# Moving the w3 weight transpose from TensorE and PSUM to scaled fp16 blocks turned by DMA, with the first pair's router moved to the common groups

A Trainium2 kernel in raw Bass, reviewed for correctness before it was run.

## The reference

~~~python
import numpy as np
import jax
import jax.numpy as jnp
def _softmax(x, axis=-1):
    return jax.nn.softmax(x, axis=axis)
def _gelu(x):
    return jax.nn.gelu(x, approximate=True)
def _silu(x):
    return jax.nn.silu(x)
def _sigmoid(x):
    return jax.nn.sigmoid(x)
def _layernorm(x, axis=-1, eps=1e-05):
    m = jnp.mean(x, axis=axis, keepdims=True)
    v = jnp.var(x, axis=axis, keepdims=True)
    return (x - m) / jnp.sqrt(v + eps)
def _scatter_add(tgt, idx, src, axis=0):
    return tgt.at[idx].add(src)
def _segment_sum(src, seg, n):
    return jax.ops.segment_sum(src, seg, n)
kernel_name = 'mk_flamingo_gated_d1_seqx_r2_16b317'
def setup_inputs(seed: int=0):
    np.random.seed(seed)
    _w = jnp.asarray
    def _rec_inputs():
        import jax
        import jax.numpy as jnp
        _rk = jax.random.key(seed)
        x = -0.0003929 + 0.9999 * jax.random.normal(jax.random.fold_in(_rk, 1), (16, 256, 1024), jnp.float32)
        _lenS = 256 - jax.random.randint(jax.random.fold_in(_rk, 7), (16,), 0, max(1, 256 // 4) + 1, jnp.int32)
        _lenS2 = 256 - jax.random.randint(jax.random.fold_in(_rk, 8), (16,), 0, max(1, 256 // 4) + 1, jnp.int32)
        _ctx_1024P = jax.random.normal(jax.random.fold_in(_rk, 11), (16, 16, 512), jnp.float32)
        _ctx_1024c = jax.random.dirichlet(jax.random.fold_in(_rk, 511), 0.3 * jnp.ones((16,), jnp.float32), (16, 256))
        _ctx_1024t = jnp.einsum('bsk,bkd->bsd', _ctx_1024c, _ctx_1024P)
        _ctx_1024t = _ctx_1024t * jax.lax.rsqrt(jnp.mean(jnp.square(_ctx_1024t)) + 1e-12) * 0.953939
        ctx_1024 = 4.13588e-05 + 0.999923 * (_ctx_1024t + 0.3 * jax.random.normal(jax.random.fold_in(_rk, 611), (16, 256, 512), jnp.float32))
        _validS = jnp.arange(256)[None, :] < _lenS[:, None]
        _validS2 = jnp.arange(256)[None, :] < _lenS2[:, None]
        _causal = jnp.tril(jnp.ones((256, 256), dtype=bool))
        mask_Bx1x2048_ff1 = jnp.where(jnp.ones((16, 1, 1024), dtype=bool), 1.0, 0.0).astype(jnp.float32)
        mask_Bx1x1024_ff1 = jnp.where(jnp.ones((16, 1, 512), dtype=bool), 1.0, 0.0).astype(jnp.float32)
        _g = jax.random.normal(jax.random.fold_in(_rk, 9001), (2, 1), jnp.float32)
        _g = jnp.sign(_g) * jnp.maximum(jnp.abs(_g), 1.0) + (_g == 0) * 1.0
        g_xattn = _g[0]
        g_ffn = _g[1]
        return (x, ctx_1024, mask_Bx1x2048_ff1, mask_Bx1x1024_ff1, g_xattn, g_ffn)
    x, ctx_1024, mask_Bx1x2048_ff1, mask_Bx1x1024_ff1, g_xattn, g_ffn = _rec_inputs()
    def _L0_xattn_setup():
        import jax, jax.numpy as jnp
        import numpy as np
        B, E, COND, TX, TY, H = (16, 256, 256, 1024, 512, 8)
        D = E // H
        SCALE = float(E // H ** 0.5)
        EPS = 1e-05
        def _ws(w):
            m = w.mean(axis=1, keepdims=True)
            v = w.var(axis=1, keepdims=True)
            return (w - m) * jax.lax.rsqrt(v + EPS)
        def _conv(x, w, b, mask):
            out = jnp.einsum('oc,bct->bot', _ws(w), x) + b[None, :, None]
            return out * mask
        key = jax.random.key(seed)
        ks = jax.random.split(key, 12)
        inp = {'x': jax.random.normal(ks[0], (B, E, TX), jnp.float32), 'y': jax.random.normal(ks[1], (B, COND, TY), jnp.float32), 'mask': jnp.ones((B, 1, TX), jnp.float32), 'mask_cond': jnp.ones((B, 1, TY), jnp.float32), 'wq': jax.random.normal(ks[2], (E, COND), jnp.float32) * 0.02, 'bq': jnp.zeros((E,), jnp.float32), 'wk': jax.random.normal(ks[3], (E, COND), jnp.float32) * 0.02, 'bk': jnp.zeros((E,), jnp.float32), 'wv': jax.random.normal(ks[4], (E, E), jnp.float32) * 0.02, 'bv': jnp.zeros((E,), jnp.float32), 'wo': jax.random.normal(ks[5], (E, E), jnp.float32) * 0.02, 'bo': jnp.zeros((E,), jnp.float32), 'gamma': jnp.ones((E,), jnp.float32), 'beta': jnp.zeros((E,), jnp.float32)}
        return inp
    _L0_xattn_all = _L0_xattn_setup()
    _L0_xattn_in = {k: v for k, v in _L0_xattn_all.items() if k in ('wq', 'bq', 'wk', 'bk', 'wv', 'bv', 'wo', 'bo', 'gamma', 'beta')}
    del _L0_xattn_all
    def _L0_ffn_setup():
        import jax, jax.numpy as jnp
        import numpy as np
        TOP_K = 2
        key = jax.random.key(seed)
        ks = jax.random.split(key, 5)
        B, S, D, INTER, E = (4, 1024, 1024, 1024, 8)
        x = jax.random.normal(ks[0], (B, S, D), dtype=jnp.float32)
        w1 = jax.random.normal(ks[1], (INTER, D), dtype=jnp.float32) * (1.0 / np.sqrt(D))
        w3 = jax.random.normal(ks[2], (INTER, INTER), dtype=jnp.float32) * (1.0 / np.sqrt(INTER))
        w2 = jax.random.normal(ks[3], (D, INTER), dtype=jnp.float32) * (1.0 / np.sqrt(INTER))
        wr = jax.random.normal(ks[4], (E, D), dtype=jnp.float32) * (1.0 / np.sqrt(D))
        return {'x': x, 'w1': w1, 'w3': w3, 'w2': w2, 'wr': wr}
    _L0_ffn_all = _L0_ffn_setup()
    _L0_ffn_in = {k: v for k, v in _L0_ffn_all.items() if k in ('w1', 'w3', 'w2', 'wr')}
    del _L0_ffn_all
    return {'x': x, 'ctx_1024': ctx_1024, 'mask_Bx1x2048_ff1': mask_Bx1x2048_ff1, 'mask_Bx1x1024_ff1': mask_Bx1x1024_ff1, 'g_xattn': g_xattn, 'g_ffn': g_ffn, 'L0_xattn_wq': _L0_xattn_in['wq'], 'L0_xattn_bq': _L0_xattn_in['bq'], 'L0_xattn_wk': _L0_xattn_in['wk'], 'L0_xattn_bk': _L0_xattn_in['bk'], 'L0_xattn_wv': _L0_xattn_in['wv'], 'L0_xattn_bv': _L0_xattn_in['bv'], 'L0_xattn_wo': _L0_xattn_in['wo'], 'L0_xattn_bo': _L0_xattn_in['bo'], 'L0_xattn_gamma': _L0_xattn_in['gamma'], 'L0_xattn_beta': _L0_xattn_in['beta'], 'L0_ffn_w1': _L0_ffn_in['w1'], 'L0_ffn_w3': _L0_ffn_in['w3'], 'L0_ffn_w2': _L0_ffn_in['w2'], 'L0_ffn_wr': _L0_ffn_in['wr']}
def reference(x, ctx_1024, mask_Bx1x2048_ff1, mask_Bx1x1024_ff1, g_xattn, g_ffn, L0_xattn_wq, L0_xattn_bq, L0_xattn_wk, L0_xattn_bk, L0_xattn_wv, L0_xattn_bv, L0_xattn_wo, L0_xattn_bo, L0_xattn_gamma, L0_xattn_beta, L0_ffn_w1, L0_ffn_w3, L0_ffn_w2, L0_ffn_wr):
    import jax
    import jax.numpy as jnp
    def _L0_xattn_ref(x, y, mask, mask_cond, wq, bq, wk, bk, wv, bv, wo, bo, gamma, beta):
        import jax, jax.numpy as jnp
        import numpy as np
        B, E, COND, TX, TY, H = (16, 256, 256, 1024, 512, 8)
        D = E // H
        SCALE = float(E // H ** 0.5)
        EPS = 1e-05
        def _ws(w):
            m = w.mean(axis=1, keepdims=True)
            v = w.var(axis=1, keepdims=True)
            return (w - m) * jax.lax.rsqrt(v + EPS)
        def _conv(x, w, b, mask):
            out = jnp.einsum('oc,bct->bot', _ws(w), x) + b[None, :, None]
            return out * mask
        q = _conv(y, wq, bq, mask_cond)
        k = _conv(y, wk, bk, mask_cond)
        v = _conv(x, wv, bv, mask)
        split = lambda t: t.reshape(t.shape[0], H, D, t.shape[-1])
        q, k, v = (split(q), split(k), split(v))
        scores = jax.nn.softmax(jnp.einsum('bhdt,bhet->bhde', q, k) / SCALE, axis=-1)
        out = jnp.einsum('bhde,bhet->bhdt', scores, v)
        out = out.reshape(out.shape[0], E, -1)
        out = _conv(out, wo, bo, mask) + x
        mu = out.mean(axis=1, keepdims=True)
        var = out.var(axis=1, keepdims=True)
        out = (out - mu) * jax.lax.rsqrt(var + EPS) * gamma[None, :, None] + beta[None, :, None]
        return out * mask
    def _L0_ffn_ref(x, w1, w3, w2, wr):
        import jax, jax.numpy as jnp
        import numpy as np
        TOP_K = 2
        B, S, D = x.shape
        xr = x.reshape(-1, D)
        route_probs = jax.nn.softmax(xr @ wr.T, axis=-1)
        routes_k, indices_k = jax.lax.top_k(route_probs, TOP_K)
        gates = routes_k / jnp.sum(routes_k, axis=-1, keepdims=True)
        h = jax.nn.silu(xr @ w1.T)
        h = jax.nn.silu(h @ w3.T)
        h = h @ w2.T
        out = jnp.zeros_like(xr)
        for k in range(TOP_K):
            out = out.at[indices_k[:, k]].add(gates[:, k:k + 1] * h)
        return out.reshape(B, S, D)
    x = x + jnp.tanh(g_xattn[0]) * _L0_xattn_ref(_layernorm(x, axis=-1), ctx_1024, mask_Bx1x2048_ff1, mask_Bx1x1024_ff1, L0_xattn_wq, L0_xattn_bq, L0_xattn_wk, L0_xattn_bk, L0_xattn_wv, L0_xattn_bv, L0_xattn_wo, L0_xattn_bo, L0_xattn_gamma, L0_xattn_beta)
    x = x + jnp.tanh(g_ffn[0]) * _L0_ffn_ref(_layernorm(x, axis=-1), L0_ffn_w1, L0_ffn_w3, L0_ffn_w2, L0_ffn_wr)
    return x
_drawn_inputs = setup_inputs
def setup_inputs(seed=0):
    import zlib
    import numpy as np
    out = dict(_drawn_inputs(seed))
    spreads = {'L0_xattn_bq': (0.0, 0.8),
     'L0_xattn_bk': (0.0, 0.8),
     'L0_xattn_bv': (0.0, 0.8),
     'L0_xattn_bo': (0.0, 0.8),
     'L0_xattn_gamma': (1.0, 0.2),
     'L0_xattn_beta': (0.0, 0.399)}
    factors = {}
    for name, (base, spread) in spreads.items():
        noise = np.random.default_rng([zlib.crc32(name.encode()), seed]).standard_normal(out[name].shape)
        drawn = base * np.exp(spread * noise) if base else spread * noise
        out[name] = jnp.asarray(drawn.astype(out[name].dtype))
    for name, factor in factors.items():
        out[name] = (out[name] * factor).astype(out[name].dtype)
    return out
~~~

## The kernel before

This version passed the check below.

Parts that the change does not touch are left out, as marked.

~~~python
from contextlib import ExitStack
import concourse.bass as bass
from concourse import mybir
ALU = mybir.AluOpType
ACT = mybir.ActivationFunctionType
AX = mybir.AxisListType
F32 = mybir.dt.float32
F16 = mybir.dt.float16
BF16 = mybir.dt.bfloat16
I32 = mybir.dt.int32
U32 = mybir.dt.uint32
RMAX = bass.bass_isa.ReduceOp.max
P = 128
NB = 16
S = 256
T = 1024
TC = 512
HD = 32
NE = 8
CH = S // P
TT = T // P
CT = TC // P
PAIRS = NB // 2
TOK = 2 * S
FT = T // P
KT = TOK // P
GROUPS = FT + 2 * KT
STAGES = 15
EPS = 1e-5
SCORE = 1.0 / float(S // 8 ** 0.5)
XS = 1024.0
WS = 1024.0
TS = 64.0
MS = 8.0
SMALL = 16 * 15
W1_TR = range(3, 7)
ROUTER_FIRST = (7, 8, 9)
ROUTER = (1, 2, 3)
H1S = 2.0 ** -16
H2S = 2.0 ** -16
def build(nc, a, out):
    ctx = ExitStack()
    def sb(name, shape, dt=F32):
        return ctx.enter_context(nc.sbuf_tensor(name, shape, dt))
    def sem(name):
        return ctx.enter_context(nc.semaphore(name))
    def need(eng, s, count):
        if isinstance(count, int) and count <= 0:
            return
        eng.wait_ge(s, count)
    def w3_banks(g, middle=False):
        if middle:
            return range(18, 20) if g == 0 else ()
        return range(16, 18) if g == 0 else range(18 + 2 * g, 20 + 2 * g) if g < FT - 1 else ()
    def first_pair(j):
        return isinstance(j, int) and j == 0
    with ctx:
        w1b = sb("w1b", [P, FT, 2, T], F16)
        w3b = sb("w3b", [P, FT, 2, T], F16)
        w1_hi, w1_lo, w3_hi, w3_lo = w1b[:, :, 0], w1b[:, :, 1], w3b[:, :, 0], w3b[:, :, 1]
        w1f, w3f = (w[:, :, :, :].rearrange("p k a t -> p (k a t)").bitcast(F32) for w in (w1b, w3b))
        w1n, w3n = (w.rearrange("p (k f c) -> p k f c", k=FT, f=FT) for w in (w1f, w3f))
        w2t = w1f.rearrange("p (t n) -> p t n", t=FT)
        xt_hi = sb("xt_hi", [P, TT, TOK], F16)
        xt_lo = sb("xt_lo", [P, TT, TOK], F16)
        h1_hi = sb("h1_hi", [P, FT, TOK], F16)
        h1_lo = sb("h1_lo", [P, FT, TOK], F16)
        xbuf = sb("xbuf", [P, 2, 2, CH, T], F32)
        xa = [xbuf[:, 0, b] for b in range(2)]
        xs = [xbuf[:, 1, b] for b in range(2)]
        w2st = xbuf[:, :, :, :, :].rearrange("p a b c t -> p (a b c) t")
        x_hi = sb("x_hi", [P, 2, CH, T], F16)
        x_lo = sb("x_lo", [P, 2, CH, T], F16)
        mrow = sb("mrow", [P, 2, T])
        tok_hi = [x_hi[:, b] for b in range(2)]
        tok_lo = [mrow[:, b, :].bitcast(F16).rearrange("p (c t) -> p c t", c=CH) for b in range(2)]
        ya = [x_lo[:, b].rearrange("p c t -> p (c t)").bitcast(F32).rearrange("p (c t) -> p c t", c=CH)
              for b in range(2)]
        y_hi = [x_hi[:, b, 0, :].rearrange("p (c t) -> p c t", c=CH) for b in range(2)]
        y_lo = [x_hi[:, b, 1, :].rearrange("p (c t) -> p c t", c=CH) for b in range(2)]
        ub = sb("ub", [P, 2, 2048])
        qk = [ub[:, b, :].rearrange("p (t n) -> p t n", t=CT) for b in range(2)]
        u = [ub[:, b, :].rearrange("p (t n) -> p t n", t=TT) for b in range(2)]
        mtmp = sb("mtmp", [P, TC])
        act_t = sb("act_t", [P, 2, TOK])
        bv_b = act_t[:, 1, S:2 * S].rearrange("p (c n) -> p c n", c=CH)
        h2_hi = sb("h2_hi", [P, 3, TOK], F16)
        h2_lo = sb("h2_lo", [P, 3, TOK], F16)
        sblk = sb("sblk", [P, 2, CH, P])
        t1_hi = sb("t1_hi", [P, CH, S], F16)
        t1_lo = sb("t1_lo", [P, CH, S], F16)
        m_hi = sb("m_hi", [P, 2, CH, S], F16)
        m_lo = sb("m_lo", [P, 2, CH, S], F16)
        cb = sb("cb", [P, 2, S])
        bo_b = sb("bo_b", [P, S])
        qkb_b = sb("qkb_b", [P, 2 * S])
        wqk_hi = sb("wqk_hi", [P, CH, 2 * S], F16)
        wqk_lo = sb("wqk_lo", [P, CH, 2 * S], F16)
        wo_t = sb("wo_t", [P, CH, S])
        wv_hi = sb("wv_hi", [P, CH, S], F16)
        wv_lo = sb("wv_lo", [P, CH, S], F16)
        bv_hi = sb("bv_hi", [P, CH, P], F16)
# ... lines 103 to 141 left out
        e2t = sb("e2t", [P, KT, NE])
        gts = sb("gts", [P, KT, 2 * NE], F16)
        acs = qkb_b[:, 0:FT * NE].rearrange("p (f n) -> p f n", f=FT)
        wrs = x_hi[0:NE, 0].rearrange("p c t -> p (c t)").bitcast(F32)
        out8 = x_lo[0:NE, 0].rearrange("p c t -> p (c t)").bitcast(F32)
        bank = [ctx.enter_context(nc.psum_tensor(f"bank{n}", [P, 512], F32)) for n in range(8)]
        att = bank[0:4]
        fbk = bank[4:6]
        rbk, abk = bank[6], bank[7]
        wbk = bank[4:8]
        x_in = [sem(f"x_in{b}") for b in range(2)]
        out_done = [sem(f"out_done{b}") for b in range(2)]
        mrow_in = [sem(f"mrow_in{b}") for b in range(2)]
        tok_in = [sem(f"tok_in{b}") for b in range(2)]
        y_in = [sem(f"y_in{b}") for b in range(2)]
        names = """w1a_in w1b_in w3a_in w3b_in small_in
            ident_set s_zero sc_zero w_rows w_max w_all w_clamp w_bits w_scale w_tr w_hi w_lo wr_tr wr_hi wr_lo
            ws_stat ws_mv ws_var ws_rstd ws_coef ws_norm ws_tr ws_copy ws_lo
            mask_tr mask_copy mask_sq tg_set gcol_set bias_set fs_part fs_set
            mcur_set ln1_stat ln1_mv ln1_var ln1_rstd ln1_coef xs_ready xhi_ready xlo_ready mtmp_step xpre_ready
            y_max y_all y_clamp y_bits y_scale y_hi_set y_split
            qk_mm qk_evac q_ready sc_mm sm_copy sm_max sm_sub sm_exp sm_sum sm_rec s_ready
            wv_hi_set wv_lo_set bv_hi_set bv_lo_set cb_scale t1_mm t1_high t1_evac mt_mm mt_hi mt_lo cb_mm cb_evac
# ... lines 165 to 195 left out
        def _(sp):
            def load_x(j):
                for b in range(2):
                    need(sp, out_done[b], 16 * j)
                    need(sp, sm["xs2_ready"], 2 * j + b - 1)
                    sp.dma_start(xa[b], xd[2 * j + b]).then_inc(x_in[b], 16)
            def load_y(j, b):
                need(sp, sm["e_mm"], TT * (2 * j + b - 1))
                sp.dma_start(ya[b], yd[2 * j + b]).then_inc(y_in[b], 16)
            def load_mask(j, b):
                need(sp, tok_in[b], 64 * j)
                q = 2 * j + b
                sp.dma_start(mrow[:, b, :], a["mask"][q, 0, :].partition_broadcast(P)).then_inc(mrow_in[b], 16)
            def store(j):
                for b in range(2):
                    q = 2 * j + b
                    need(sp, sm["x2_ready"], 4 * q + 4)
                    sp.dma_start(od[q], xa[b]).then_inc(out_done[b], 16)
            def tokens(j):
                for b in range(2):
                    q = 2 * j + b
                    sp.wait_ge(sm["tok_lo_set"], q + 1)
                    for x, xt in ((tok_hi, xt_hi), (tok_lo, xt_lo)):
                        for c in range(CH):
                            at = slice(S * b + P * c, S * b + P * c + P)
                            sp.dma_start(xt[:, :, at], x[b][:, c, :], transpose=True).then_inc(tok_in[b], 16)
            def pair(j, last=False):
                load_x(j)
                if not last:
                    for b in range(2):
                        load_y(j + 1, b)
                store(j)
                tokens(j)
                if not last:
                    for b in range(2):
                        load_mask(j + 1, b)
            load_x(0)
            for dst, src in smalls[8:]:
                sp.dma_start(dst, src).then_inc(sm["small_in"], 16)
            for b in range(2):
                sp.dma_start(ya[b], yd[b]).then_inc(y_in[b], 16)
            for b in range(2):
                load_mask(0, b)
            sp.wait_ge(sm["small_in"], SMALL)
            for w, dst in (("w1", w1n), ("w3", w3n)):
                for k in range(FT):
                    sp.dma_start(dst[:, k], a[w].rearrange("(f p) (k c) -> k p f c", p=P, c=P)[k])\
                        .then_inc(sm[w + "ab"[k // 4] + "_in"], 16)
            for b in range(2):
                load_y(1, b)
# ... lines 246 to 251 left out
            for b in range(2):
                sp.wait_ge(out_done[b], 16 * PAIRS)
                sp.wait_ge(tok_in[b], 64 * PAIRS)
            sp.dma_start(w2st, a["w2"].rearrange("(f p) d -> p f d", p=P)).then_inc(sm["w2_in"], 16)
            sp.dma_start(wrs, out[0, 0:NE, :]).then_inc(sm["row_in"], 16)
            sp.wait_ge(sm["fin_ready"], 2)
            sp.dma_start(out[0, 0:NE, :], out8).then_inc(sm["fin_out"], 16)
            sp.wait_ge(sm["fin_out"], 16)
        @block.gpsimd
        def _(pool):
# ... lines 262 to 269 left out
            pool.iota(iot[:, :], pattern=[[1, NE]], base=0, channel_multiplier=0,
                      allow_small_or_imprecise_dtypes=True).then_inc(sm["s_zero"], 1)
            pool.wait_ge(sm["s_zero"], 1)
            pool.affine_select(out=ident[:, :], in_=ident[:, :], compare_op=ALU.not_equal, fill=1.0,
                               base=0, pattern=[[-1, P]], channel_multiplier=1).then_inc(sm["ident_set"], 1)
            def coefs(q, mvt, cot, n, eps, scale, what, used, mask=None):
                s_mv, s_var, s_rstd, s_coef = (sm[what + x] for x in ("_mv", "_var", "_rstd", "_coef"))
                pool.wait_ge(s_mv, q + 1)
# ... lines 278 to 292 left out
            def largest(n, k):
                pool.wait_ge(sm["w_max"], n + 1)
                pool.partition_all_reduce(sc[:, k, 1:2], sc[:, k, 0:1], P, RMAX).then_inc(sm["w_all"], 1)
            def y_largest(j, n):
                pool.wait_ge(sm["y_max"], 2 * j + 2)
# ... lines 298 to 307 left out
            def add_beta(j, b, c):
                q = 2 * j + b
                for n in (2 * c, 2 * c + 1):
# ... lines 311 to 321 left out
                    pool.tensor_tensor(xa[b][:, c, h], xa[b][:, c, h], mtmp[:, :], ALU.add)\
                        .then_inc(sm["mtmp_step" if n < 3 else "xpre_ready"], 1)
            def attention(j, s, jn=None):
                if s == 1 and first_pair(j):
# ... lines 326 to 370 left out
        def _(pe):
            def prepare():
# ... lines 373 to 381 left out
                for n in range(3):
                    for r in range(4):
                        w, o, c = (r // 2, r % 2, n) if n < 2 else (3, r % 2, r // 2)
                        last = pe.transpose(att[n][:, P * r:P * r + P], ws[:, 2 * w + o, P * c:P * c + P], ident[:, :])
                    last.then_inc(sm["ws_tr"], 1)
                pe.wait_ge(sm["ws_copy"], 3)
                pe.wait_ge(sm["ws_lo"], 2)
                pe.wait_ge(sm["wv_lo_set"], 1)
                pe.wait_ge(sm["bv_lo_set"], 1)
            def weight(i):
                src, n = (w1n, w3n)[i // 16], i % 16
                if i == 0:
                    pe.wait_ge(sm["mask_copy"], 1)
                    pe.wait_ge(sm["wr_lo"], 1)
                if n == 0:
                    for half in "ab":
                        pe.wait_ge(sm[f"w{1 + 2 * (i // 16)}{half}_in"], 64)
                need(pe, sm["w_lo"], i - 3 if i < 16 else i - 1)
                bk = wbk[i % 4] if i < 16 else wbk[2 + i % 2]
                for r in range(4):
                    last = pe.transpose(bk[:, P * r:P * r + P], src[:, n // 2, 4 * (n % 2) + r, :], ident[:, :])
                last.then_inc(sm["w_tr"], 1)
            def project(q, b, t):
                if t == 0:
                    pe.wait_ge(sm["y_split"], q + 1)
                if b == 0:
                    need(pe, sm["x2_ready"], 4 * q - 3 + t)
                elif t == 2:
                    pe.wait_ge(sm["sm_copy"], q)
# ... lines 411 to 491 left out
            def ffn(j, g, d):
# ... lines 493 to 495 left out
                if d == 0 and g == 0:
                    need(pe, sm["z_used"], GROUPS * j - 1)
                if d == 0 and g >= 1:
                    need(pe, sm["z_used"], GROUPS * j + g - 1)
                if g < FT:
                    if g == 0 and d == 0:
                        for b in range(2):
                            pe.wait_ge(tok_in[b], 64 * (j + 1))
                    f = slice(P * g, P * g + P)
                    parts = ((w1_hi[:, d, f], xt_hi[:, d, :]), (w1_hi[:, d, f], xt_lo[:, d, :]),
                             (w1_lo[:, d, f], xt_hi[:, d, :]))
                else:
                    if g == FT:
                        pe.wait_ge(sm["h_lo"], GROUPS * j + d + 1)
                    k, f = (g - FT) // 2, slice(TOK * (g % 2), TOK * (g % 2) + TOK)
                    tok = slice(P * k, P * k + P)
                    parts = ((h1_hi[:, d, tok], w3_hi[:, d, f]), (h1_hi[:, d, tok], w3_lo[:, d, f]),
                             (h1_lo[:, d, tok], w3_hi[:, d, f]))
                for n, (left, right) in enumerate(parts):
                    mm = pe.matmul(bk[:, :], left, right, start=d == 0 and n == 0, stop=d == FT - 1 and n == 2)
                if d == FT - 1:
                    mm.then_inc(sm["z_mm"], 1)
# ... lines 518 to 524 left out
            def gated_sum(j, g):
# ... lines 526 to 530 left out
                for m in range(4):
                    blk = 4 * (g % 2) + m
                    for n, h in enumerate((h2_hi, h2_lo)):
                        mm = pe.matmul(abk[:, 16 * blk:16 * blk + 16], h[:, g % 3, P * m:P * m + P], gts[:, k, :],
                                       start=g == FT and m == 0 and n == 0, stop=g == GROUPS - 1 and m == 3 and n == 1,
                                       skip_group_check=True)
                mm.then_inc(sm["acc_mm"], 1)
            def value_out(n):
                k, h = n // 2, n % 2
                if n == 0:
                    pe.wait_ge(sm["w2_in"], 16)
                need(pe, sm["w2_copy"], n - 3)
                for r in range(4):
                    mm = pe.transpose(att[n % 4][:, P * r:P * r + P], w2st[:, 4 * h + r, P * k:P * k + P], ident[:, :])
                mm.then_inc(sm["w2_tr"], 1)
            def group(j, g, ja=None, w3=False):
                for d in range(FT):
                    if w3 and d in (0, FT // 2):
                        for i in w3_banks(g, d > 0):
                            weight(i)
                    if ja is not None:
                        attention(ja, g - 1, d)
                    ffn(j, g, d)
                if g == (ROUTER_FIRST if w3 else ROUTER)[0]:
                    if w3:
                        pe.wait_ge(sm["w_lo"], 32)
                    router(j)
                if g >= FT + 2:
                    gated_sum(j, g - 2)
                if g == 1 and not first_pair(j):
                    gated_sum(j - 1, GROUPS - 1)
            def result(ks):
                for h in range(2):
                    for k in ks:
                        mm = pe.matmul(att[h][0:NE, :], acs[:, k, :], w2t[:, k, 512 * h:512 * h + 512],
                                       start=k == 0, stop=k == FT - 1)
                    if k == FT - 1:
                        mm.then_inc(sm["fin_mm"], 1)
            prepare()
            for s in range(STAGES):
                if s in W1_TR:
                    for i in range(4):
                        weight(4 * (s - W1_TR[0]) + i)
                for d in range(FT):
                    attention(0, s, d)
            pe.wait_ge(sm["w_lo"], 16)
            group(0, 0, w3=True)
            for g in range(1, GROUPS + 1):
                group(0, g, 1, w3=True)
            with pe.Fori(0, PAIRS - 2) as i:
                for g in range(1, GROUPS + 1):
                    group(i + 1, g, i + 2)
            for g in range(1, GROUPS):
                group(PAIRS - 1, g)
                if FT - 1 <= g < GROUPS - 1:
                    value_out(2 * (g - FT + 1))
                    value_out(2 * (g - FT + 1) + 1)
            gated_sum(PAIRS - 1, GROUPS - 2)
# ... lines 589 to 595 left out
        def _(act):
# ... lines 597 to 602 left out
            for dst, src in smalls[:8]:
                act.dma_start(dst, src).then_inc(sm["small_in"], 16)
            for b in range(2):
                normed(b, b, co, sm["ln1_coef"], sm["xs_ready"])
# ... lines 607 to 612 left out
            for n in range(3):
                act.wait_ge(sm["ws_tr"], n + 1)
                if n < 2:
                    act.activation(wqk_hi[:, n, :], att[n][:, :], ACT.Copy, scale=WS).then_inc(sm["ws_copy"], 1)
                else:
                    act.activation(wo_t[:, :, :], att[n][:, :].rearrange("p (c n) -> p c n", c=CH), ACT.Copy)\
                        .then_inc(sm["ws_copy"], 1)
            act.wait_ge(sm["ws_norm"], 8)
            act.activation(wv_hi[:, :, :], ws[:, 4:6, :], ACT.Copy, scale=WS).then_inc(sm["wv_hi_set"], 1)
            act.wait_ge(sm["w_scale"], 1)
            act.wait_ge(sm["bias_set"], 1)
            act.activation(bv_hi[:, :, :], bv_b[:, :, :], ACT.Copy, scale=sc[:, 3, 2:3]).then_inc(sm["bv_hi_set"], 1)
            act.wait_ge(sm["wr_tr"], 1)
            act.activation(wr_t[:, :, 0:NE], fbk[1][:, 0:FT * NE].rearrange("p (d n) -> p d n", d=FT), ACT.Copy,
                           scale=sc[:, 2, 2:3]).then_inc(sm["wr_hi"], 1)
            def weight(i):
                dst, n, k = (w1_hi, w3_hi)[i // 16], i % 16, i // 16
                if n == 0:
                    act.wait_ge(sm["w_scale"], 2 + k)
                act.wait_ge(sm["w_tr"], 2 * (i // 2) + 2)
                bk = wbk[i % 4] if i < 16 else wbk[2 + i % 2]
                act.activation(dst[:, n // 2, 512 * (n % 2):512 * (n % 2) + 512], bk[:, :], ACT.Copy,
                               scale=sc[:, k, 2:3]).then_inc(sm["w_hi"], 1)
            def y_high(j, b):
                act.wait_ge(sm["y_scale"], j + 1)
                need(act, tok_in[b], 64 * j)
                act.activation(y_hi[b], ya[b], ACT.Copy, scale=ysc[:, 1, b:b + 1]).then_inc(sm["y_hi_set"], 1)
            def attention(j, s):
                if s in (0, 2):
                    b, q = s // 2, 2 * j + s // 2
                    for t in range(CT):
                        act.wait_ge(sm["qk_evac"], CT * q + t + 1)
                        act.activation(qk[b][:, t, 0:S], qk[b][:, t, 0:S], ACT.Copy, scale=mcc[:, b, t:t + 1])\
                            .then_inc(sm["q_ready"], 1)
                if s in (1, 3):
                    q = 2 * j + s // 2
                    act.wait_ge(sm["sm_sub"], q + 1)
                    act.activation(dg[:, :, :], dg[:, :, :], ACT.Exp, scale=SCORE).then_inc(sm["sm_exp"], 1)
                if s in (4, 5):
                    b, q = s - 4, 2 * j + s - 4
# ... lines 653 to 656 left out
                    act.wait_ge(sm["cb_mm"], q + 1)
                    act.activation(cb[:, b, :], att[3][:, 0:S], ACT.Copy, scale=fs[:, 4:5]).then_inc(sm["cb_evac"], 1)
                if s in (3, 4):
                    q = 2 * j + s - 3
                    act.wait_ge(sm["t1_mm"], q + 1)
                    act.activation(t1_hi[:, :, :], att[3][:, :].rearrange("p (c n) -> p c n", c=CH), ACT.Copy,
                                   scale=TS).then_inc(sm["t1_high"], 1)
                if s in (8, 9):
                    b, q = s - 8, 2 * j + s - 8
                    act.wait_ge(sm["cn_coef"], q + 1)
                    for t in range(TT):
                        act.activation(u[b][:, t, :], u[b][:, t, :], ACT.Identity, bias=coc[:, 3, t:t + 1],
                                       scale=coc[:, 2, t:t + 1]).then_inc(sm["v_ready"], 1)
                if s in (10, 11):
                    b, q = s - 10, 2 * j + s - 10
                    normed(q, b, co2, sm["ln2_coef"], sm["xs2_ready"])
                    act.wait_ge(sm["xs2_ready"], q + 1)
                    act.activation(tok_hi[b], xs[b], ACT.Copy).then_inc(sm["tok_hi_set"], 1)
            def attention_late(j, s, jn=None):
                if s in (13, 14) and jn is not None:
# ... lines 677 to 679 left out
            def ffn(j, g):
                first = g < FT
                act.wait_ge(sm["z_mm"], GROUPS * j + g + 1)
                act.activation(act_t[:, g % 2, :], fbk[g % 2][:, :], ACT.Tanh,
                               scale=fs[:, 0:1] if first else fs[:, 1:2]).then_inc(sm["th_ready"], 1)
                if g >= FT + 3:
                    act.wait_ge(sm["acc_mm"], 8 * j + g - FT - 2)
                act.wait_ge(sm["z_used"], GROUPS * j + g + 1)
                act.activation(h1_hi[:, g, :] if first else h2_hi[:, g % 3, :], act_t[:, g % 2, :], ACT.Copy,
                               scale=H1S if first else H2S).then_inc(sm["h_hi"], 1)
            def gates(j):
                act.wait_ge(sm["rt_gap"], j + 1)
                act.activation(gd[:, 1, :], gd[:, 0, :], ACT.Exp, scale=fs[:, 2:3]).then_inc(sm["rt_exp"], 1)
            def group(j, g, ja=None, w3=False, jn=None):
                if w3:
                    for i in w3_banks(g):
                        weight(i)
                if ja is not None and g > 0:
                    attention(ja, g - 1)
                if w3:
                    for i in w3_banks(g, middle=True):
                        weight(i)
                if w3 and g == FT:
                    act.wait_ge(sm["fs_set"], 2)
                ffn(j, g)
                if ja is not None:
                    attention_late(ja, g - 1, jn)
                if g == (ROUTER_FIRST if w3 else ROUTER)[1]:
                    gates(j)
            def row_sums(k):
                for half in "ab":
                    act.wait_ge(sm[f"w{1 + 2 * k}{half}_in"], 64)
                for f in range(FT):
                    spoil = ((xt_hi, xt_lo), (h1_hi, h1_lo))[k][f // 4][:, 2 * (f % 4):2 * (f % 4) + 2, :]
                    spoil = spoil.rearrange("p a n -> p (a n)").rearrange("p (k c) -> p k c", k=FT)
                    act.activation(spoil.bitcast(BF16), (w1n, w3n)[k][:, :, f, :], ACT.Abs,
                                   accum_out=wsum[:, k, f:f + 1]).then_inc(sm["w_rows"], 1)
            for b in range(2):
                y_high(0, b)
            row_sums(0)
            for s in range(STAGES):
# ... lines 721 to 725 left out
                if s in (4, 6):
                    b = (s - 4) // 2
                    act.wait_ge(sm["qk_mm"], CT * (b + 1))
                    act.activation(x_hi[:, b], xs[b], ACT.Copy).then_inc(sm["xhi_ready"], 1)
                if s == 6:
                    row_sums(1)
# ... lines 732 to 739 left out
            for g in range(GROUPS):
                group(PAIRS - 1, g)
                if FT - 1 <= g < GROUPS - 1:
                    for n in (2 * (g - FT + 1), 2 * (g - FT + 1) + 1):
                        act.wait_ge(sm["w2_tr"], n + 1)
                        at = slice(512 * (n % 2), 512 * (n % 2) + 512)
                        act.activation(w2t[:, n // 2, at], att[n % 4][:, :], ACT.Copy).then_inc(sm["w2_copy"], 1)
        @block.vector
        def _(dve):
# ... lines 749 to 764 left out
            def y_low(j, b):
                dve.wait_ge(sm["y_hi_set"], 2 * j + b + 1)
                dve.scalar_tensor_tensor(out=y_lo[b], in0=ya[b], scalar=ysc[:, 1, b:b + 1], in1=y_hi[b],
                                         op0=ALU.mult, op1=ALU.subtract).then_inc(sm["y_split"], 1)
            def powers(n, ks, src):
                dve.tensor_scalar(sc[:, ks, 0], src, 1e-30, None, ALU.max).then_inc(sm["w_clamp"], 1)
                dve.wait_ge(sm["w_clamp"], n + 1)
                si = sc[:, ks, :].bitcast(I32)
# ... lines 773 to 776 left out
                dve.tensor_scalar(si[:, :, 3], si[:, :, 0], -float(14 << 23), None, ALU.add)\
                    .then_inc(sm["w_scale"], 1)
                dve.wait_ge(sm["w_scale"], n + 1)
            def scale_of(n, k):
                dve.tensor_reduce(sc[:, k, 0:1], wsum[:, k, :], AX.X, ALU.max,
                                  apply_absolute_value=True).then_inc(sm["w_max"], 1)
                dve.wait_ge(sm["w_all"], n)
                powers(n, slice(k, k + 1), sc[:, k, 1:2])
            def prepare():
# ... lines 786 to 821 left out
                for n in range(2):
                    dve.wait_ge(sm["ws_copy"], n + 1)
                    dve.scalar_tensor_tensor(out=wqk_lo[:, n, :], in0=att[n][:, :], scalar=WS, in1=wqk_hi[:, n, :],
                                             op0=ALU.mult, op1=ALU.subtract).then_inc(sm["ws_lo"], 1)
                dve.wait_ge(sm["wv_hi_set"], 1)
                dve.scalar_tensor_tensor(out=wv_lo[:, :, :], in0=ws[:, 4:6, :], scalar=WS, in1=wv_hi[:, :, :],
                                         op0=ALU.mult, op1=ALU.subtract).then_inc(sm["wv_lo_set"], 1)
                y_scale(0)
                powers(0, slice(2, 4), ms[:, 1, 2:4])
                dve.tensor_scalar(fs[:, 4:5], sc[:, 3, 3:4], XS / TS, None, ALU.mult).then_inc(sm["cb_scale"], 1)
                dve.wait_ge(sm["bv_hi_set"], 1)
                dve.scalar_tensor_tensor(out=bv_lo[:, :, :], in0=bv_b[:, :, :], scalar=sc[:, 3, 2:3], in1=bv_hi[:, :, :],
                                         op0=ALU.mult, op1=ALU.subtract).then_inc(sm["bv_lo_set"], 1)
                dve.wait_ge(sm["wr_hi"], 1)
                dve.scalar_tensor_tensor(out=wr_t[:, :, NE:2 * NE],
                                         in0=fbk[1][:, 0:FT * NE].rearrange("p (d n) -> p d n", d=FT),
                                         scalar=sc[:, 2, 2:3], in1=wr_t[:, :, 0:NE], op0=ALU.mult, op1=ALU.subtract)\
                    .then_inc(sm["wr_lo"], 1)
            def weight_scale(k):
                dve.wait_ge(sm["w_rows"], FT * (k + 1))
                scale_of(1 + k, k)
                scales(k)
            def weight(i):
                (hi, lo), n, k = ((w1_hi, w1_lo), (w3_hi, w3_lo))[i // 16], i % 16, i // 16
                at = slice(512 * (n % 2), 512 * (n % 2) + 512)
                bk = wbk[i % 4] if i < 16 else wbk[2 + i % 2]
                dve.wait_ge(sm["w_hi"], i + 1)
                dve.scalar_tensor_tensor(out=lo[:, n // 2, at], in0=bk[:, :], scalar=sc[:, k, 2:3],
                                         in1=hi[:, n // 2, at], op0=ALU.mult, op1=ALU.subtract)\
                    .then_inc(sm["w_lo"], 1)
            def scales(k):
                if k == 0:
                    dve.tensor_scalar(fs[:, 0:1], sc[:, 0, 3:4], 0.5 / XS, None, ALU.mult)
                    dve.tensor_scalar(fs[:, 2:3], sc[:, 2, 3:4], 1.0 / XS, None, ALU.mult).then_inc(sm["fs_set"], 1)
                else:
                    dve.tensor_scalar(fs[:, 1:2], sc[:, 0, 3:4], sc[:, 1, 3:4], 1 / (4 * XS * H1S), ALU.mult, ALU.mult)\
                        .then_inc(sm["fs_part"], 1)
                    dve.wait_ge(sm["fs_part"], 1)
# ... lines 860 to 877 left out
            def m_low(q, b):
                dve.wait_ge(sm["mt_hi"], q + 1)
                dve.scalar_tensor_tensor(out=m_lo[:, b], in0=att[2][:, :].rearrange("p (c n) -> p c n", c=CH),
                                         scalar=MS / (WS * TS), in1=m_hi[:, b], op0=ALU.mult, op1=ALU.subtract).then_inc(sm["mt_lo"], 1)
            def softmax(q, b):
                dve.wait_ge(sm["sc_mm"], q + 1)
# ... lines 884 to 890 left out
                dve.tensor_tensor(dg[:, :, :], dg[:, :, :], dr[:, 0, :].unsqueeze(2).broadcast_to([P, CH, HD]),
                                  ALU.subtract).then_inc(sm["sm_sub"], 1)
                dve.wait_ge(sm["sm_exp"], q + 1)
                dve.tensor_reduce(dr[:, 1, :], dg[:, :, :], AX.X, ALU.add).then_inc(sm["sm_sum"], 1)
# ... lines 895 to 909 left out
            def attention_out(q, b):
# ... lines 911 to 914 left out
                for t in range(TT):
                    bk = att[t % 4]
                    dve.wait_ge(sm["e_mm"], TT * q + t + 1)
                    dve.tensor_tensor(u[b][:, t, :], u[b][:, t, :], bk[:, 0:S], ALU.add).then_inc(sm["e_xt"], 1)
                    if t > 0:
                        stats(t - 1)
# ... lines 921 to 930 left out
            def residual(q, b):
                dve.wait_ge(sm["xpre_ready"], q + 1)
                dve.wait_ge(*((sm["ln1_mv"], q + 2) if b == 0 else (sm["ln2_mv"], q)))
                def stats(n):
                    dve.wait_ge(sm["x2_ready"], 4 * q + n + 1)
# ... lines 936 to 956 left out
            def attention(j, s):
# ... lines 958 to 985 left out
                if s in (11, 12):
                    b, q = s - 11, 2 * j + s - 11
                    dve.wait_ge(sm["tok_hi_set"], q + 1)
                    dve.tensor_tensor(tok_lo[b], xs[b], tok_hi[b], ALU.subtract).then_inc(sm["tok_lo_set"], 1)
            def y_next(j, s):
                if s in (10, 11):
# ... lines 992 to 997 left out
            def ffn(j, g):
# ... lines 999 to 1005 left out
                dve.scalar_tensor_tensor(out=lo, in0=buf, scalar=H1S if first else H2S, in1=hi,
                                         op0=ALU.mult, op1=ALU.subtract).then_inc(sm["h_lo"], 1)
            def top_two(j):
                dve.wait_ge(sm["rt_mm"], j + 1)
# ... lines 1010 to 1018 left out
                dve.wait_ge(sm["rt_max"], j + 1)
                dve.tensor_tensor(gd[:, 0, :], top[:, :, 1], top[:, :, 0], ALU.subtract).then_inc(sm["rt_gap"], 1)
                for k in range(KT):
                    ins = dve.max_index(topi[:, k, :], top[:, k, :], lgs[:, k, :])
                ins.then_inc(sm["rt_idx"], 1)
                dve.wait_ge(sm["rt_idx"], j + 1)
                dve.tensor_copy(topf[:, :, :], topi[:, :, 0:2]).then_inc(sm["rt_idx2"], 1)
            def gates(j):
                dve.wait_ge(sm["rt_exp"], j + 1)
                dve.tensor_scalar(gd[:, 0, :], gd[:, 1, :], 1.0, None, ALU.add).then_inc(sm["rt_den"], 1)
# ... lines 1029 to 1042 left out
                ins.then_inc(sm["rt_sel"], 1)
                dve.wait_ge(sm["rt_sel"], j + 1)
                dve.tensor_tensor(e1t[:, :, :], e1t[:, :, :], e2t[:, :, :], ALU.add).then_inc(sm["rt_gate"], 1)
                dve.wait_ge(sm["rt_gate"], j + 1)
                dve.tensor_copy(gts[:, :, 0:NE], e1t[:, :, :]).then_inc(sm["gates_hi"], 1)
                dve.wait_ge(sm["gates_hi"], j + 1)
                dve.tensor_tensor(gts[:, :, NE:2 * NE], e1t[:, :, :], gts[:, :, 0:NE], ALU.subtract)\
                    .then_inc(sm["gates_ready"], 1)
            def group(j, g, ja=None, w3=False, jn=None):
                if w3:
                    for i in w3_banks(g):
                        weight(i)
                if ja is not None and g > 0:
                    attention(ja, g - 1)
                if w3:
                    for i in w3_banks(g, middle=True):
                        weight(i)
                if g == (ROUTER_FIRST if w3 else ROUTER)[2]:
                    gates(j)
                ffn(j, g)
                if g == 1 and not first_pair(j):
                    add_sums(j - 1)
                if g == 0 and ja is not None:
                    masks(ja)
                if jn is not None:
                    y_next(jn, g - 1)
                if g == (ROUTER_FIRST if w3 else ROUTER)[1]:
                    top_two(j)
            def add_sums(j):
                dve.wait_ge(sm["acc_mm"], 8 * (j + 1))
                dve.wait_ge(sm["acc_ready"], j + 1)
                dve.tensor_tensor(acc[:, :, :], acc[:, :, :], abk[:, 0:P].rearrange("p (k n) -> p k n", k=FT),
                                  ALU.add).then_inc(sm["acc_ready"], 1)
            def last_sums(h):
                blocks = slice(4 * h, 4 * h + 4)
                dve.wait_ge(sm["acc_mm"], 8 * PAIRS - 1 + h)
                dve.wait_ge(sm["acc_ready"], PAIRS + h)
# ... lines 1080 to 1120 left out
_INS = {"x": "x", "ctx": "ctx_1024", "mask": "mask_Bx1x2048_ff1", "mask_cond": "mask_Bx1x1024_ff1",
# ... lines 1122 to 1126 left out
def kernel(**inputs):
# ... lines 1128 to 1133 left out
    for short, name in _INS.items():
        v = _np.ascontiguousarray(inputs[name])
        arrays[f"in_{short}_dram"] = v
        aps[short] = nc.dram_tensor(f"in_{short}_dram", v.shape, _mybir.dt.from_np(v.dtype), kind="ExternalInput").ap()
    out = nc.dram_tensor("out_0_dram", (NB, S, T), _mybir.dt.from_np(_np.dtype("float32")), kind="ExternalOutput").ap()
# ... lines 1139 to 1142 left out
~~~

## The change

The third weight matrix no longer goes through PE transposes and PSUM evacuation. ScalarE and VectorE scale each 128-column block of `w3n` in its natural layout and split it into fp16 high and low parts. The parts are staged in three slots borrowed from `h2` and the upper half of `h1`, which are idle at that point, and SP DMA-transposes them over the bytes of the original block. With banks 6 and 7 free of w3 work, the first pair's router can run at groups 1 to 3 like every other pair.

~~~diff
--- before.py
+++ after.py
@@ -33,9 +33,8 @@
 TS = 64.0
 MS = 8.0
 SMALL = 16 * 15
 W1_TR = range(3, 7)
-ROUTER_FIRST = (7, 8, 9)
 ROUTER = (1, 2, 3)
 H1S = 2.0 ** -16
 H2S = 2.0 ** -16
 def build(nc, a, out):
@@ -47,12 +46,12 @@
     def need(eng, s, count):
         if isinstance(count, int) and count <= 0:
             return
         eng.wait_ge(s, count)
-    def w3_banks(g, middle=False):
-        if middle:
-            return range(18, 20) if g == 0 else ()
-        return range(16, 18) if g == 0 else range(18 + 2 * g, 20 + 2 * g) if g < FT - 1 else ()
+    def w3_slot(k):
+        return (0, 1, 2, 0, 1, 2, 0, 0)[k], (0, 0, 0, 1, 1, 1, 2, 3)[k]
+    def w3_blocks(g):
+        return {0: (0, 1, 2), 1: (3,), 2: (4, 5), 3: (6,), 5: (7,)}.get(g, ())
     def first_pair(j):
         return isinstance(j, int) and j == 0
     with ctx:
         w1b = sb("w1b", [P, FT, 2, T], F16)
@@ -64,8 +63,10 @@
         xt_hi = sb("xt_hi", [P, TT, TOK], F16)
         xt_lo = sb("xt_lo", [P, TT, TOK], F16)
         h1_hi = sb("h1_hi", [P, FT, TOK], F16)
         h1_lo = sb("h1_lo", [P, FT, TOK], F16)
+        h2_hi = sb("h2_hi", [P, 3, TOK], F16)
+        h2_lo = sb("h2_lo", [P, 3, TOK], F16)
         xbuf = sb("xbuf", [P, 2, 2, CH, T], F32)
         xa = [xbuf[:, 0, b] for b in range(2)]
         xs = [xbuf[:, 1, b] for b in range(2)]
         w2st = xbuf[:, :, :, :, :].rearrange("p a b c t -> p (a b c) t")
@@ -78,15 +79,16 @@
               for b in range(2)]
         y_hi = [x_hi[:, b, 0, :].rearrange("p (c t) -> p c t", c=CH) for b in range(2)]
         y_lo = [x_hi[:, b, 1, :].rearrange("p (c t) -> p c t", c=CH) for b in range(2)]
         ub = sb("ub", [P, 2, 2048])
+        half = [[h[:, at] for h, at in ((h2, slice(0, 2)), (h1, slice(4, 6)), (h1, slice(6, 8)))]
+                for h1, h2 in ((h1_hi, h2_hi), (h1_lo, h2_lo))]
+        w3_part = [[h.rearrange("p a n -> p (a n)") for h in hs] for hs in half]
         qk = [ub[:, b, :].rearrange("p (t n) -> p t n", t=CT) for b in range(2)]
         u = [ub[:, b, :].rearrange("p (t n) -> p t n", t=TT) for b in range(2)]
         mtmp = sb("mtmp", [P, TC])
         act_t = sb("act_t", [P, 2, TOK])
         bv_b = act_t[:, 1, S:2 * S].rearrange("p (c n) -> p c n", c=CH)
-        h2_hi = sb("h2_hi", [P, 3, TOK], F16)
-        h2_lo = sb("h2_lo", [P, 3, TOK], F16)
         sblk = sb("sblk", [P, 2, CH, P])
         t1_hi = sb("t1_hi", [P, CH, S], F16)
         t1_lo = sb("t1_lo", [P, CH, S], F16)
         m_hi = sb("m_hi", [P, 2, CH, S], F16)
@@ -151,8 +153,9 @@
         wbk = bank[4:8]
         x_in = [sem(f"x_in{b}") for b in range(2)]
         out_done = [sem(f"out_done{b}") for b in range(2)]
         mrow_in = [sem(f"mrow_in{b}") for b in range(2)]
+        w3_turned = [sem(f"w3_turned{n}") for n in range(3)]
         tok_in = [sem(f"tok_in{b}") for b in range(2)]
         y_in = [sem(f"y_in{b}") for b in range(2)]
         names = """w1a_in w1b_in w3a_in w3b_in small_in
             ident_set s_zero sc_zero w_rows w_max w_all w_clamp w_bits w_scale w_tr w_hi w_lo wr_tr wr_hi wr_lo
@@ -218,10 +221,19 @@
                     for x, xt in ((tok_hi, xt_hi), (tok_lo, xt_lo)):
                         for c in range(CH):
                             at = slice(S * b + P * c, S * b + P * c + P)
                             sp.dma_start(xt[:, :, at], x[b][:, c, :], transpose=True).then_inc(tok_in[b], 16)
+            def w3_turn(k):
+                slot, used = w3_slot(k)
+                sp.wait_ge(sm["w_lo"], 17 + k)
+                for part, w in zip(w3_part, (w3_hi, w3_lo)):
+                    sp.dma_start(w[:, k, :].rearrange("c (f p) -> c f p", f=FT), part[slot], transpose=True)\
+                        .then_inc(w3_turned[slot], 16)
             def pair(j, last=False):
                 load_x(j)
+                if j == 1:
+                    for k in range(FT):
+                        w3_turn(k)
                 if not last:
                     for b in range(2):
                         load_y(j + 1, b)
                 store(j)
@@ -388,17 +400,17 @@
                 pe.wait_ge(sm["ws_lo"], 2)
                 pe.wait_ge(sm["wv_lo_set"], 1)
                 pe.wait_ge(sm["bv_lo_set"], 1)
             def weight(i):
-                src, n = (w1n, w3n)[i // 16], i % 16
+                src, n = w1n, i
                 if i == 0:
                     pe.wait_ge(sm["mask_copy"], 1)
                     pe.wait_ge(sm["wr_lo"], 1)
                 if n == 0:
                     for half in "ab":
-                        pe.wait_ge(sm[f"w{1 + 2 * (i // 16)}{half}_in"], 64)
-                need(pe, sm["w_lo"], i - 3 if i < 16 else i - 1)
-                bk = wbk[i % 4] if i < 16 else wbk[2 + i % 2]
+                        pe.wait_ge(sm[f"w1{half}_in"], 64)
+                need(pe, sm["w_lo"], i - 3)
+                bk = wbk[i % 4]
                 for r in range(4):
                     last = pe.transpose(bk[:, P * r:P * r + P], src[:, n // 2, 4 * (n % 2) + r, :], ident[:, :])
                 last.then_inc(sm["w_tr"], 1)
             def project(q, b, t):
@@ -504,8 +516,11 @@
                     f = slice(P * g, P * g + P)
                     parts = ((w1_hi[:, d, f], xt_hi[:, d, :]), (w1_hi[:, d, f], xt_lo[:, d, :]),
                              (w1_lo[:, d, f], xt_hi[:, d, :]))
                 else:
+                    if g == FT and d == 0 and first_pair(j):
+                        for slot, n in enumerate((4, 2, 2)):
+                            pe.wait_ge(w3_turned[slot], 32 * n)
                     if g == FT:
                         pe.wait_ge(sm["h_lo"], GROUPS * j + d + 1)
                     k, f = (g - FT) // 2, slice(TOK * (g % 2), TOK * (g % 2) + TOK)
                     tok = slice(P * k, P * k + P)
@@ -542,19 +557,14 @@
                 need(pe, sm["w2_copy"], n - 3)
                 for r in range(4):
                     mm = pe.transpose(att[n % 4][:, P * r:P * r + P], w2st[:, 4 * h + r, P * k:P * k + P], ident[:, :])
                 mm.then_inc(sm["w2_tr"], 1)
-            def group(j, g, ja=None, w3=False):
+            def group(j, g, ja=None):
                 for d in range(FT):
-                    if w3 and d in (0, FT // 2):
-                        for i in w3_banks(g, d > 0):
-                            weight(i)
                     if ja is not None:
                         attention(ja, g - 1, d)
                     ffn(j, g, d)
-                if g == (ROUTER_FIRST if w3 else ROUTER)[0]:
-                    if w3:
-                        pe.wait_ge(sm["w_lo"], 32)
+                if g == ROUTER[0]:
                     router(j)
                 if g >= FT + 2:
                     gated_sum(j, g - 2)
                 if g == 1 and not first_pair(j):
@@ -573,11 +583,11 @@
                         weight(4 * (s - W1_TR[0]) + i)
                 for d in range(FT):
                     attention(0, s, d)
             pe.wait_ge(sm["w_lo"], 16)
-            group(0, 0, w3=True)
+            group(0, 0)
             for g in range(1, GROUPS + 1):
-                group(0, g, 1, w3=True)
+                group(0, g, 1)
             with pe.Fori(0, PAIRS - 2) as i:
                 for g in range(1, GROUPS + 1):
                     group(i + 1, g, i + 2)
             for g in range(1, GROUPS):
@@ -625,15 +635,20 @@
             act.wait_ge(sm["wr_tr"], 1)
             act.activation(wr_t[:, :, 0:NE], fbk[1][:, 0:FT * NE].rearrange("p (d n) -> p d n", d=FT), ACT.Copy,
                            scale=sc[:, 2, 2:3]).then_inc(sm["wr_hi"], 1)
             def weight(i):
-                dst, n, k = (w1_hi, w3_hi)[i // 16], i % 16, i // 16
-                if n == 0:
-                    act.wait_ge(sm["w_scale"], 2 + k)
+                if i == 0:
+                    act.wait_ge(sm["w_scale"], 2)
                 act.wait_ge(sm["w_tr"], 2 * (i // 2) + 2)
-                bk = wbk[i % 4] if i < 16 else wbk[2 + i % 2]
-                act.activation(dst[:, n // 2, 512 * (n % 2):512 * (n % 2) + 512], bk[:, :], ACT.Copy,
-                               scale=sc[:, k, 2:3]).then_inc(sm["w_hi"], 1)
+                act.activation(w1_hi[:, i // 2, 512 * (i % 2):512 * (i % 2) + 512], wbk[i % 4][:, :], ACT.Copy,
+                               scale=sc[:, 0, 2:3]).then_inc(sm["w_hi"], 1)
+            def w3_block(k):
+                slot, used = w3_slot(k)
+                if k == 0:
+                    act.wait_ge(sm["w_scale"], 3)
+                need(act, w3_turned[slot], 32 * used)
+                act.activation(w3_part[0][slot], w3n[:, k].rearrange("p f c -> p (f c)"), ACT.Copy,
+                               scale=sc[:, 1, 2:3]).then_inc(sm["w_hi"], 1)
             def y_high(j, b):
                 act.wait_ge(sm["y_scale"], j + 1)
                 need(act, tok_in[b], 64 * j)
                 act.activation(y_hi[b], ya[b], ACT.Copy, scale=ysc[:, 1, b:b + 1]).then_inc(sm["y_hi_set"], 1)
@@ -690,22 +705,22 @@
             def gates(j):
                 act.wait_ge(sm["rt_gap"], j + 1)
                 act.activation(gd[:, 1, :], gd[:, 0, :], ACT.Exp, scale=fs[:, 2:3]).then_inc(sm["rt_exp"], 1)
             def group(j, g, ja=None, w3=False, jn=None):
-                if w3:
-                    for i in w3_banks(g):
-                        weight(i)
                 if ja is not None and g > 0:
                     attention(ja, g - 1)
-                if w3:
-                    for i in w3_banks(g, middle=True):
-                        weight(i)
+                if w3 and g in (4, 6, FT):
+                    slot = (4, 6, FT).index(g)
+                    act.wait_ge(w3_turned[(1, 2, 0)[slot]], (64, 64, 128)[slot])
                 if w3 and g == FT:
                     act.wait_ge(sm["fs_set"], 2)
+                if w3:
+                    for k in w3_blocks(g):
+                        w3_block(k)
                 ffn(j, g)
                 if ja is not None:
                     attention_late(ja, g - 1, jn)
-                if g == (ROUTER_FIRST if w3 else ROUTER)[1]:
+                if g == ROUTER[1]:
                     gates(j)
             def row_sums(k):
                 for half in "ab":
                     act.wait_ge(sm[f"w{1 + 2 * k}{half}_in"], 64)
@@ -841,14 +856,18 @@
                 dve.wait_ge(sm["w_rows"], FT * (k + 1))
                 scale_of(1 + k, k)
                 scales(k)
             def weight(i):
-                (hi, lo), n, k = ((w1_hi, w1_lo), (w3_hi, w3_lo))[i // 16], i % 16, i // 16
-                at = slice(512 * (n % 2), 512 * (n % 2) + 512)
-                bk = wbk[i % 4] if i < 16 else wbk[2 + i % 2]
+                at = slice(512 * (i % 2), 512 * (i % 2) + 512)
                 dve.wait_ge(sm["w_hi"], i + 1)
-                dve.scalar_tensor_tensor(out=lo[:, n // 2, at], in0=bk[:, :], scalar=sc[:, k, 2:3],
-                                         in1=hi[:, n // 2, at], op0=ALU.mult, op1=ALU.subtract)\
+                dve.scalar_tensor_tensor(out=w1_lo[:, i // 2, at], in0=wbk[i % 4][:, :], scalar=sc[:, 0, 2:3],
+                                         in1=w1_hi[:, i // 2, at], op0=ALU.mult, op1=ALU.subtract)\
+                    .then_inc(sm["w_lo"], 1)
+            def w3_block(k):
+                slot, used = w3_slot(k)
+                dve.wait_ge(sm["w_hi"], 17 + k)
+                dve.scalar_tensor_tensor(out=w3_part[1][slot], in0=w3n[:, k].rearrange("p f c -> p (f c)"),
+                                         scalar=sc[:, 1, 2:3], in1=w3_part[0][slot], op0=ALU.mult, op1=ALU.subtract)\
                     .then_inc(sm["w_lo"], 1)
             def scales(k):
                 if k == 0:
                     dve.tensor_scalar(fs[:, 0:1], sc[:, 0, 3:4], 0.5 / XS, None, ALU.mult)
@@ -1048,26 +1067,23 @@
                 dve.wait_ge(sm["gates_hi"], j + 1)
                 dve.tensor_tensor(gts[:, :, NE:2 * NE], e1t[:, :, :], gts[:, :, 0:NE], ALU.subtract)\
                     .then_inc(sm["gates_ready"], 1)
             def group(j, g, ja=None, w3=False, jn=None):
-                if w3:
-                    for i in w3_banks(g):
-                        weight(i)
                 if ja is not None and g > 0:
                     attention(ja, g - 1)
+                if g == ROUTER[2]:
+                    gates(j)
                 if w3:
-                    for i in w3_banks(g, middle=True):
-                        weight(i)
-                if g == (ROUTER_FIRST if w3 else ROUTER)[2]:
-                    gates(j)
+                    for k in w3_blocks(g):
+                        w3_block(k)
                 ffn(j, g)
                 if g == 1 and not first_pair(j):
                     add_sums(j - 1)
                 if g == 0 and ja is not None:
                     masks(ja)
                 if jn is not None:
                     y_next(jn, g - 1)
-                if g == (ROUTER_FIRST if w3 else ROUTER)[1]:
+                if g == ROUTER[1]:
                     top_two(j)
             def add_sums(j):
                 dve.wait_ge(sm["acc_mm"], 8 * (j + 1))
                 dve.wait_ge(sm["acc_ready"], j + 1)
~~~

## The check

The check is the build for the chip, then a run in the instruction-level simulator with its race detector on. The run must end, and the outputs must be finite and agree with the reference within bounds. The ways it can end:

A. it passes
B. a data race: two accesses to the same memory (SBUF, PSUM or DRAM) that nothing orders, a PSUM bank conflict among them
C. a semaphore race: a wait that different increments can meet, or an increment or clear that is not ordered with a wait and can change what the wait sees
D. deadlock or hang: instructions wait on each other for ever, whether the build finds the cycle, the simulator stops, or the run times out
E. NaN or inf turns up in an output or on the way
F. wrong values: finite, but they differ from the reference by more than the check allows
G. a read of memory that was never written or still holds another tile's data, or an access out of bounds
H. the build refuses the kernel: no space, an operand or instruction that the hardware rules do not allow, or a check of the builder such as low-precision accumulation
I. the chip stops the program with an error

## The review, before the run

**Layout.** `w3n[:, k]` covers exactly the bytes of `w3_hi[:, k]` and `w3_lo[:, k]`. The old path left `w3[128f+p, 128k+c]` at `[c, k, 128f+p]`. The new source is `[p, (f c)]` and the destination is `"c (f p) -> c f p"`. `tokens` already uses this transpose form, from `[128, 1024]` to `[128, 8, 128]`, with block-major columns, so the result is the same. Dtype is fp16, and slot and block offsets are multiples of 2048 bytes.

**In-place overwrite of w3n.** ACT reads block k and raises `w_hi`. DVE waits `17 + k`, reads the block and raises `w_lo`. SP waits `sm["w_lo"], 17 + k` before either DMA. The w1 path contributes exactly 16 to both semaphores, so the offsets are right. ACT waited for both w3 loads in `row_sums(1)`, and DVE inherits that.

**Staging slots.** The slot order is 0,1,2,0,1,2,0,0, giving 4, 2 and 2 uses. Each turn adds 32, so the totals are 128, 64 and 64, which match the PE waits `(4, 2, 2)`. Before reuse, ACT waits `32 * used`. That covers both DMA reads and, through SP's `w_lo` wait, DVE's read of the high part. DVE's write of the low part follows `w_hi`. A slot's next turn cannot start before the previous one has landed, so increments from different turns do not mix.

**Sharing with h1 and h2.**
- `row_sums(1)` spoils h1, but the first block waits `w_scale` 3, which DVE raises after `w_rows` 16.
- Rows 4–5 are first written as activations at group 4, after `w3_turned[1]` 64.
- Rows 6–7 are first written at group 6, after `w3_turned[2]` 64.
- h2 is first written at group 8, after `w3_turned[0]` 128.
- DVE's low activation parts read the high parts, so they follow ACT.
- PE does not read h1 before group 8.

**Deadlock trace.**
- Blocks 0–2 at group 0 need no turn.
- Block 3 (group 1) needs turn 0.
- Blocks 4 and 5 (group 2) need turns 1 and 2.
- Block 6 (group 3) needs turn 3.
- Block 7 (group 5) needs turn 6.
- Each of these turns needs only a `w_lo` from an earlier group.
- SP reaches `pair(1)` after store, tokens and mask work that depends on attention 0 only.
- SP then holds `load_y(2, ...)` until block 7. That load already needed `e_mm` 24, a late product of attention 1, and `y_next` wants it only at stages 10 and 11.
- ACT and DVE keep the same order: attention, blocks, ffn. DVE's `gates` precedes block 6 but needs only ACT's group 2.

**PSUM and router.** Banks 6 and 7 were last used by w1, and PE waits `w_lo` 16 before group 0. The router's groups 1, 2, 3 are the order the later pairs already use. `fs[:, 2:3]` is written in `scales(0)` right after `fs[:, 0:1]`, which group 0 already needs. The removed `w_lo` 32 wait only protected bank 6.

**Transposing streams.** The Trainium skill's page "DMA: Bandwidth & Descriptors" warns that transposes from two streams corrupt each other. All the transposes shown are issued from SP, so there is one stream.

**Numerics and space.** The same scale and split are used, only before the transpose, and the DMA moves bits. SBUF size is unchanged, and three semaphores are added. No shown use of `ROUTER_FIRST` or `w3_banks` remains.

**Least trusted place.** `if j == 1:` in SP's `pair` is unguarded, unlike `first_pair`, and the calling lines are not shown. If that loop used a register, this test could not pick out pair 1. Six hidden lines fit `store(0)`, `tokens(0)`, a two-line mask loop and a two-line Python loop over pairs, so an integer is likely. A smaller doubt is whether the builder accepts a transpose whose destination is fully contiguous.

A 82%, B 4%, C 2%, D 5%, E 0.5%, F 2%, G 0.5%, H 3.5%, I 0.5%.

Forecast: A.

## The result

The version passed the check. It also gave the right result on a Trainium2 chip.

## Which parts matter

Each of these was run through the same check:

- the change without its part at lines 222 to 400 (from `def pair(j, last=False):`) of the kernel before: deadlocked ("DeadlockException: Deadlock detected! / simulate(): machine quiescent with 68 timeline(s) still parked — deadlock: /   core 0 I-111: parked on SemWait { wait: SyncWait { sync_type: semaphore, id: 194, ant_name: Some("e_mm"), wait_mode: sem_ge_imm, wait_value: Some(24), wait_reg: None }, receive_overhead_ns: 0 }")

## Why

**The turns are needed, and a run shows it.** The left-out part holds `w3_turn`, its call in `pair`, and edits to PE's `weight` that compute the same values for `i < 16`. So in effect only the turns are missing, and the run deadlocked.

In code order, ACT's `w3_block(3)` at group 1 asks `need(act, w3_turned[slot], 32 * used)`, which is slot 0 at 32. The only increment of that semaphore, `.then_inc(w3_turned[slot], 16)`, was removed. ACT stops before `ffn(0, 1)`. DVE stops at `w_hi` 20, and PE runs out no later than its `z_used` wait for group 3.

The printed waiter is `e_mm` at 24. That equals `TT * (2 * j + b - 1)` for `load_y(2, 0)`, which SP issues in `pair(1)`. DVE's `attention_out` can also ask 24, but by this trace DVE stops earlier. That the waiter is SP is inferred, since the message names no engine.

**The position of the turns keeps the whole version alive.** SP runs `load_x(1)`, then the eight turns, then `load_y(2, 0)`. `load_x(1)` needs only results of pair 0. The turns need `w_lo` 17 to 24, which DVE raises at groups 0, 1, 2, 3 and 5. Each reuse of a slot waits for a turn whose block belongs to an earlier group.

Had the turns stood after the `load_y` loop, SP would wait for `e_mm` 24. That count comes from pair 1's attention, interleaved with pair 0's groups. Those groups would wait for ACT at block 3, and ACT for turn 0 behind SP's wait. That is a cycle (not run).

**The block is overwritten in place, after both reads.** DVE's `dve.wait_ge(sm["w_hi"], 17 + k)` follows ACT's read of `w3n[:, k]`. SP's `sp.wait_ge(sm["w_lo"], 17 + k)` follows DVE's read. The w1 path leaves both counts at 16. A wait of `16 + k` on SP would let the transposes overwrite the block before DVE had read it (not run).

**Slot reuse counts both DMAs.** Each turn adds 32 to its slot's semaphore, and the next use waits `32 * used`. No turn on a slot can start before the previous one has landed, so counts of different turns do not mix. With `16 * used`, one turn's two DMAs could be unfinished when the slot is rewritten (not run).

**The borrowed rows return in time.** Slot 1 is `h1` rows 4 and 5, first used as activations at group 4, and ACT waits for 64. Slot 2 is rows 6 and 7, needed at group 6, and again ACT waits for 64. Slot 0 is `h2` rows 0 and 1, first written as activations at groups 9 and 10 (group 8 writes row 2), and ACT waits for 128 at group 8. PE's `enumerate((4, 2, 2))` asks the same totals before it reads w3.

**Router and layout.** Banks 6 and 7 lose their w3 users. PE's `pe.wait_ge(sm["w_lo"], 16)` before group 0 closes the w1 use, so groups 1 to 3 are free for the router. Layout and split were confirmed by the check and by the chip's right result.

**Not settled.** The call of `pair` is not printed. The message's `sem_ge_imm` with value 24 fits a plain integer `j`, and the pass agrees. No run removes the slot waits or the ACT waits at groups 4, 6 and 8, and no timing is shown.

## On a chip

This version did run on a Trainium2 chip and gave the right result, which rests on the reported outcome. Nothing shown here says that a simulator pass alone would rule out the silent corruption that the Trainium skill's "DMA: Bandwidth & Descriptors" page describes for transposes in flight on two descriptor streams. Every DMA transpose in the printed code is issued from SP, so the printed code keeps to one stream.

## The review in hindsight

The forecast was right. The deciding step was the trace of all eight blocks against the turns, together with "SP then holds `load_y(2, ...)` until block 7. That load already needed `e_mm` 24". The same count, 24, appears in the run without the turns.

The review noted the order on SP but did not say that it is essential. It treats the delay of `load_y` as harmless, which was right for this version. The order with the turns behind `load_y`, which by the trace above would deadlock (not run), was not the one under review.

The place it trusted least, `if j == 1:`, was held open by the unprinted call. The pass closes it, and the immediate wait value in the tool message fits its guess of an integer loop. Its doubt whether the builder takes a transpose with a contiguous destination was also closed by the pass.

## What to carry to other kernels

When work moves from a compute engine to an in-order DMA issuer, check what the waits ahead of it need and what is held up behind it. The run without the turns stopped for want of the increments they supply; no run tested their position. For staging slots that are reused, check that each wait asks for the sum over every DMA of every use so far, and that no later DMA on the same semaphore can start before the DMAs that the wait counts have landed. The Trainium skill's "DMA: Bandwidth & Descriptors" page says that an intermediate semaphore value does not tell which bytes have landed.
